# A change to a kernel

A Trainium2 kernel in raw Bass. Each change is traced through the code before it is run; then its result is given, and at the end why.

## The inputs

From the reference program:

~~~python
kernel_name = 'mk_xattn_ffn_d1_seqx_r4_43d380'
~~~

The reference program's inputs, by name, type and shape:

~~~text
x: float32 [4, 512, 512]
ctx_512: float32 [4, 512, 128]
L0_xattn_W_k: float32 [128, 128]
L0_xattn_b_k: float32 [128]
L0_xattn_ln_gamma: float32 [512]
L0_xattn_ln_beta: float32 [512]
L0_ffn_Wg: float32 [8, 512, 512]
L0_ffn_Wu: float32 [8, 512, 512]
L0_ffn_Wd: float32 [8, 512, 512]
L0_ffn_Ga: float32 [2, 512, 64]
L0_ffn_Gb: float32 [2, 64, 512]
L0_ffn_Ua: float32 [2, 512, 64]
L0_ffn_Ub: float32 [2, 64, 512]
L0_ffn_Da: float32 [2, 512, 64]
L0_ffn_Db: float32 [2, 64, 512]
L0_ffn_Wr: float32 [512, 8]
L0_ffn_temperature: float32 [1]
~~~

## The kernel

This version passes the check below. Parts that the changes do not touch are left out, as marked.

~~~python
import math
from contextlib import ExitStack
import concourse.bass as bass
from concourse import mybir
B, S, D = 4, 512, 512
C = 128
E, F, R = 8, 512, 64
P = 128
KT = D // P
FT = F // P
TT = S // P
NBLK = B
LORA_EXPERTS = 2
POSITIONS = E
PLAIN = E - LORA_EXPERTS
PAIRS = ((0, 1), (2, 3))
FIRST_HALF = -1
EARLIER = FT
UNIT_CREDIT = 2
BLOCK_CREDIT = 4
GOLDEN_CENTER = 1.0 / math.e
GOLDEN_LOWER = 0.5 - math.log(4.0 / 3.0)
Z_LOWER = math.log(GOLDEN_LOWER / (1.0 - GOLDEN_LOWER))
Z_UPPER = 2.0 ** -23
SCALE = 512.0 ** -0.5
LN_EPS = 1e-5
SIM_EPS = 1e-6
EPS_OF_VAR = SIM_EPS / SCALE ** 2
# ... lines 29 to 34 stand in the diff
QUADS = [(k, which, m) for k in range(SWAP + 1) for which in (GATE, UP) for m in range(2)] \
    + [(k - (which == DOWN), which, m) for k in range(SWAP + 1, STEPS) for which in (GATE, DOWN, UP) for m in range(2)]
NUMBER = {quad: n for n, quad in enumerate(QUADS)}
FINISHED = [which != DOWN and SWAP < k for k, which, m in QUADS]
FIRST_STORED, LAST_STORED = 4, 4 * SWAP
B11, T1, B22, T2, T3, B21, T4 = range(7)
OPERAND = {1: B11, 5: T1, 6: T2, 3: B22, 2: B21, 7: T3, 4: T4}
BANK_B, BANK_C = 1, 2
COMBO = {1: 2, 2: 3, 3: 7, 4: 1, 5: 4, 6: 5, 7: 6}
C12, C11, C22, C21 = 0, 1, 2, 3
DOWN_ORDER = (0, 2, 1, 3)
LORA_JOBS = ((0, 2), (0, 0), (0, 1), (1, 2), (1, 0), (1, 1))
HALF = S // 2
FIRST, SECOND, WHOLE = slice(0, HALF), slice(HALF, S), slice(0, S)
def xattn_ffn_kernel(nc, x, xT, ctxT, wkT, bk, gamma, beta, wg, wu, wd, loraT, lora, wr, temperature, out):
    fp32 = mybir.dt.float32
    f32r = mybir.dt.float32r
    ALU = mybir.AluOpType
    ACT = mybir.ActivationFunctionType
    AX = mybir.AxisListType
    with ExitStack() as ctx:
        def sb(name, shape, dt=fp32):
            return ctx.enter_context(nc.sbuf_tensor(name, shape, dt))
        def sem(name):
            return ctx.enter_context(nc.semaphore(name))
        arena_at = nc.sbuf_base + (-nc.sbuf_base) % 32
        arena = sb("arena", [P, (32 + 64 + 72 + 16 + 16) * 256])
        KB = 1024
        def at(name, kb, shape, dt=fp32):
            return nc.alloc_sbuf_tensor_at(name, shape, dt, offset=arena_at + int(kb * KB))
        xacc = at("xacc", 0, [P, B * TT * D])
        xT_hi = at("xT_hi", 32, [P, B * KT * S], f32r)
        xn_first = at("xn_first", 48, [P, TT, S])
        xT_lo = at("xT_lo", 64, [P, B * KT * S], f32r)
        first_raw_all = at("first_raw_all", 64, [P, B * KT * S])
        kvT_hi, kvT_lo, outT_hi, outT_lo = (at(name, kb, [P, S], f32r) for name, kb in
                                            (("kvT_hi", 56), ("kvT_lo", 58), ("outT_hi", 60), ("outT_lo", 62)))
        w_raw = at("w_raw", 96, [P, 3, 4, 512])
        w_hi = at("w_hi", 120, [P, 3, 4, 512], f32r)
        w_lo = at("w_lo", 144, [P, 3, 4, 512], f32r)
        mid_hi = at("mid_hi", 168, [P, FT, S], f32r)
        mid_lo = at("mid_lo", 176, [P, FT, S], f32r)
        silu = at("silu", 184, [P, 2, S])
        mid = at("mid", 188, [P, 2, S])
        zt = at("zt", 192, [P, TT, S])
        acc_t = at("acc_t", 0, [P, FT, 2, S])
        rw_rows = at("rw_rows", 24, [P, 2, S])
        down_u2 = at("down_u2", 28, [P, S])
# ... lines 83 to 114 left out
        rw_spill = nc.dram_tensor("rw_spill", [2, TT, E, P], fp32, kind="Internal").ap()
# ... lines 116 to 118 left out
        wr_sb = sb("wr_sb", [P, KT, E])
# ... lines 120 to 123 left out
        wr_split = sb("wr_split", [P, KT, 2 * E], f32r)
        small_ident = sb("small_ident", [2 * E, 2 * E])
        neg_half = sb("neg_half", [P, TT])
        below = sb("below", [P, E, E], mybir.dt.bfloat16)
# ... lines 128 to 138 left out
        z = sb("z", [P, TT, E])
        dist = sb("dist", [P, TT, E])
        tanh_z = sb("tanh_z", [P, TT, E])
        w_zone = sb("w_zone", [P, TT, E])
        fb = sb("fb", [P, TT, E])
        rank = sb("rank", [P, TT, E])
        beats = sb("beats", [P, TT, E, E], mybir.dt.uint8)
        ties = sb("ties", [P, TT, E, E], mybir.dt.uint8)
        rsums = sb("rsums", [P, 2, TT])
        rw = sb("rw", [P, B * TT * E])
# ... lines 149 to 155 left out
        logitsT_early = in_raw(8, 1)[0:2 * E, :]
        logitsT_last = in_raw(4, 1)[0:2 * E, :]
# ... lines 158 to 163 left out
        tiles = ctx.enter_context(nc.psum_tensor("tiles", [P, 4, 512], fp32))
        gate_up = ctx.enter_context(nc.psum_tensor("gate_up", [P, 4, 512], fp32))
# ... lines 166 to 221 left out
        logitsT_mm = sem("logitsT_mm")
        logitsT_read = sem("logitsT_read")
        logits_mm = sem("logits_mm")
        logits_read = sem("logits_read")
# ... lines 226 to 288 left out
        def logitsT_of(a):
            return logitsT_last if a == B - 1 else logitsT_early
# ... lines 291 to 334 left out
        def down_bank(d):
            return tiles[:, 3 * (d % 2), :]
# ... lines 337 to 341 left out
        def gate_bank(j):
            return gate_up[:, 3 * (j % 2), :]
# ... lines 344 to 347 left out
        def _(sp):
# ... lines 349 to 471 left out
            for k in range(1, SWAP + 1):
# ... lines 473 to 498 left out
                if k == SWAP - 1:
                    sp.wait_ge(rw_turned_copied, 1)
                    sp.dma_start(rw_spill.rearrange("b t e p -> (b t e) p"), rw_turned[0:2 * TT * E, :]).then_inc(rw_stored, 16)
# ... lines 502 to 535 left out
        def _(pool):
# ... lines 537 to 544 left out
            nc.gpsimd.affine_select(out=below[:, :, :], in_=below[:, :, :], compare_op=ALU.is_gt, fill=0.0,
                                    base=0, pattern=[[1, E], [-1, E]], channel_multiplier=0).then_inc(masks_made, 1)
            nc.gpsimd.affine_select(out=small_ident[:, :], in_=small_ident[:, :], compare_op=ALU.not_equal, fill=1.0,
                                    base=0, pattern=[[-1, 2 * E]], channel_multiplier=1).then_inc(masks_made, 1)
# ... lines 549 to 607 left out
            def first_expert(n, tokens=WHOLE):
# ... lines 609 to 611 left out
                if tokens == SECOND:
# ... lines 613 to 620 left out
            first_expert(0, SECOND)
# ... lines 622 to 644 left out
        def _(act):
# ... lines 646 to 665 left out
            def unit_silu(n, f, tokens):
# ... lines 667 to 669 left out
                nc.scalar.activation(silu[:, f % 2, tokens], gate_up[:, 2 * (f % 2), tokens], ACT.Silu)\
# ... lines 671 to 684 left out
            def copy_kv(a):
                act.wait_ge(kv_mm, 2 * a + 1)
                act.wait_ge(out_mm, 2 * a)
                nc.scalar.activation(kv, gate_up[:, 2, :].rearrange("p (j d) -> p j d", j=4), ACT.Copy, scale=1.0 / S)\
                  .then_inc(kv_ready, 1)
            def copy_kvT(a):
                act.wait_ge(kv_mm, 2 * a + 2)
                reach(act, sim_mm, a * TT)
                nc.scalar.activation(kvT, gate_up[:, 3, :], ACT.Identity, bias=bk_col[:, 0:1]).then_inc(kvT_ready, 1)
            def copy_outT(a, banks, hs=range(2)):
                for h in hs:
                    act.wait_ge(out_mm, 2 * a + h + 1)
                    nc.scalar.activation(outT[:, h * HALF:(h + 1) * HALF], banks[:, OUT_BANK[h], 0:HALF], ACT.Copy)\
# ... lines 698 to 705 left out
            def router_functions(a):
                act.wait_ge(logits_read, a + 1)
                nc.scalar.activation(tanh_z[:, :, :], z[:, :, :], ACT.Tanh, scale=0.5).then_inc(router_act, 1)
                act.wait_ge(router_act, 4 * a + 1)
                nc.scalar.activation(dist[:, :, :], tanh_z[:, :, :], ACT.Abs, scale=0.5, bias=half_less_center[:, 0:1])\
                  .then_inc(router_act, 1)
                act.wait_ge(router_act, 4 * a + 2)
                nc.scalar.activation(w_zone[:, :, :], dist[:, :, :], ACT.Exp, scale=-1.0 / 0.1).then_inc(router_act, 1)
                nc.scalar.activation(fb[:, :, :], dist[:, :, :], ACT.Exp, scale=-1.0 / 0.3).then_inc(router_act, 1)
# ... lines 715 to 724 left out
                    else:
                        act.wait_ge(transposed, a * TT)
                nc.scalar.activation(xn(a, t), tile_of(a, t), ACT.Identity, scale=rstd[:, 2, t:t + 1], bias=shift[:, t:t + 1])\
                  .then_inc(xn_ready, 1)
            def x_high_part(a, t, bank):
                act.wait_ge(transposed, a * TT + t + 1)
                nc.scalar.activation(block_of(xT_hi, a)[:, :, t * P:(t + 1) * P],
                                     bank.rearrange("p (k i) -> p k i", k=KT), ACT.Copy).then_inc(xT_hi_ready, 1)
            def lora_high_parts(q):
                act.wait_ge(lora_loaded, 80 * q + 80)
                nc.scalar.activation(lora_a_split[:, :], lora_a[:, :], ACT.Copy).then_inc(lora_hi, 1)
                nc.scalar.activation(lora_b_hi[:, :], lora_b[:, :], ACT.Copy).then_inc(lora_hi, 1)
            act.wait_ge(bk_loaded, 16)
            copy_kvT(0)
            copy_outT(0, tiles)
            act.wait_ge(const_loaded, 64)
            nc.scalar.activation(wr_split[:, :, 0:E], wr_sb[:, :, :], ACT.Copy).then_inc(wr_hi_made, 1)
            center_context(1)
            exps(0, PAIRS[0])
            split_first_quarter(0).then_inc(first_hi_made, 1)
            copy_kv(1)
            split_first_quarter(1).then_inc(w_hi_made, 1)
            copy_kvT(1)
            act.wait_ge(gu_loaded[1], 32)
            split_gate_up(0, 1, first_raw)
            copy_outT(1, gate_up, (0,))
            for t in PAIRS[0]:
                normalise(0, t, True, 1)
            copy_outT(1, gate_up, (1,))
            for t in PAIRS[0]:
                x_high_part(0, t, tiles[:, SIM_BANK[t], :])
            act.wait_ge(gu_loaded[2], 32)
            split_gate_up(0, 2, first_raw)
            exps(0, PAIRS[1])
            unit(FIRST_HALF, 0, FIRST)
            split_gate_up(0, 3, first_raw)
            unit(FIRST_HALF, 1, FIRST)
            for t in PAIRS[1]:
                normalise(0, t, True, 2)
            unit(FIRST_HALF, 2, FIRST)
            for t in PAIRS[1]:
                x_high_part(0, t, tiles[:, SIM_BANK[t], :])
            unit(FIRST_HALF, FT - 1, FIRST)
            scores_high_parts(1)
            act.wait_ge(d_loaded, 16)
            split_down(first_raw)
            act.wait_ge(center_made, 1)
            def first_expert(n, more, tokens=WHOLE):
# ... lines 773 to 779 stand in the diff
                if more:
                    copy_kv(n + 2)
                    copy_kvT(n + 2)
                if tokens == SECOND:
                    exps(n + 1, PAIRS[0])
# ... lines 785 to 790 stand in the diff
                    unit_silu(n, 3, tokens)
                    normalise(n + 1, 0, more, n + 3)
                    unit_high_part(n, 3, tokens)
                else:
                    unit(n, 3, tokens)
                    normalise(n + 1, 0, more, n + 3)
                for t in range(1, TT):
                    normalise(n + 1, t, more, n + 3)
                for t in range(TT):
                    x_high_part(n + 1, t, gate_up[:, t, :])
            first_expert(0, True, SECOND)
            first_expert(1, True)
            first_expert(B - 2, False)
            unit(B - 1, 0)
            unit(B - 1, 1)
            router_functions(B - 1)
            def t_high_part(to, source, made):
                act.wait_ge(t_made, made)
                nc.scalar.activation(to, source, ACT.Copy).then_inc(t_hi_made, 1)
            t_high_part(xT_hi[:, KT * S:KT * S + 2 * S], t3_sum[:, :], 2)
            act.wait_ge(logits_mm, B)
            t_high_part(tx_hi[:, 2, :], tx_sum[:, 2, :], 3)
            unit(B - 1, 2)
            def piece_high_part(n):
                if not FINISHED[n]:
                    act.wait_ge(piece_summed[n % 3], 4 * raw_in_slot(n))
                    nc.scalar.activation(piece_hi[n % 3][:, :, :], piece[n % 3][:, 1:8, :], ACT.Copy)\
                       .then_inc(piece_hi_made, 1)
            def wd_high_part(k):
                act.wait_ge(wd_loaded, 16 * plain_step(k) + 16)
                nc.scalar.activation(wd_hi[:, :, :], wd_raw[:, :, :], ACT.Copy).then_inc(wd_hi_made, 1)
            def copy_p1(j):
                act.wait_ge(p_mm[1], j + 1)
                if j % 4 in (1, 2):
                    act.wait_ge(gates_made, 8 * (j // 4) + 4 * (j % 4 - 1) + C11 + 1)
                else:
                    reach(act, mids_made, mids_before(j))
                nc.scalar.activation(gate_up[:, BANK_C, :], gate_bank(j), ACT.Copy).then_inc(s1_made, 1)
            def copy_p5(j):
                act.wait_ge(p_mm[5], j + 1)
                reach(act, c_made[C22], j)
                nc.scalar.activation(p5_sb[:, :], gate_up[:, BANK_B, :], ACT.Copy).then_inc(p5_made, 1)
            def copy_u2(j):
                act.wait_ge(p_mm[6], j + 1)
                reach(act, c_made[C12], j)
                nc.scalar.activation(u2_sb, rows_of(gate_bank(j)), ACT.Copy).then_inc(u2_made, 1)
            def gate_silu(k, m, c):
                j = 4 * k + m
# ... lines 839 to 841 left out
                elif c == C11:
                    act.wait_ge(p_mm[2], j + 1)
                    nc.scalar.activation(gates[m][:, c, :], gate_up[:, BANK_C, :], ACT.Silu).then_inc(gates_made, 1)
# ... lines 845 to 858 left out
            def copy_q1(d):
# ... lines 860 to 862 left out
                nc.scalar.activation(tiles[:, BANK_C, :], down_bank(d), ACT.Copy).then_inc(q_copied, 1)
            def copy_q5(d):
# ... lines 865 to 867 left out
                nc.scalar.activation(down_p5[:, :], tiles[:, BANK_B, :], ACT.Copy).then_inc(q_copied, 1)
# ... lines 869 to 893 left out
            for k in range(SWAP + 1):
# ... lines 895 to 973 left out
                if k == SWAP - 1:
                    act.wait_ge(rw_turned_mm, 1)
                    nc.scalar.activation(rw_turned[0:2 * TT * E, :], tiles[0:2 * TT * E, 0, 0:P], ACT.Copy)\
# ... lines 977 to 1043 left out
        def _(dve):
# ... lines 1045 to 1091 left out
                    nc.vector.bn_stats(bn[:, t, :], tile_of(a, t)).then_inc(bn_done[0], 1)
                spread(0, mv1, a, EPS_OF_VAR, EPS_OF_VAR * LN_EPS)
            def scores_low_parts(a):
                for i, (lo, full, hi) in enumerate(((kvT_lo, kvT, kvT_hi), (outT_lo, outT, outT_hi))):
                    dve.wait_ge(scores_hi, 2 * (a - 1) + i + 1)
                    nc.vector.tensor_tensor(lo[:, :], full, plain(hi[:, :]), ALU.subtract).then_inc(scores_lo, 1)
            def sim_scores(a, logits_of=None):
                for t in range(TT):
                    dve.wait_ge(sim_mm, a * TT + t + 1)
                    if t == 0:
                        dve.wait_ge(var_ready[0], a + 2)
                        set_eps(1, 0, 0.0)
                    if t == TT - 1 and logits_of is not None:
                        read_logits(logits_of, gate_up)
                    nc.vector.bn_stats(bn[:, t, :], tiles[:, SIM_BANK[t], :]).then_inc(bn_done[1], 1)
                spread(1, mv2, a, 1.0, 0.0, plus=0)
                read_scores(range(TT))
            def read_scores(ts):
                for t in ts:
                    nc.vector.scalar_tensor_tensor(zt[:, t, :], tiles[:, SIM_BANK[t], :], mv2[:, t, 0:1], gamma_sb[:, :],
                                                   ALU.subtract, ALU.mult).then_inc(sim_read, 1)
            def sim_norm(a, pair, rstd_count=None):
                dve.wait_ge(rstd_ready[1], a + 2 if rstd_count is None else rstd_count)
                for t in pair:
                    dve.wait_ge(sim_read, a * TT + t + 1)
                    nc.vector.scalar_tensor_tensor(zt[:, t, :], zt[:, t, :], rstd[:, 1, t:t + 1], beta_sb[:, :],
                                                   ALU.mult, ALU.add).then_inc(z_ready, 1)
            def row_maxima(a, pair):
                for t in pair:
                    dve.wait_ge(z_ready, a * TT + t + 1)
                    nc.vector.tensor_reduce(negmax[:, t:t + 1], zt[:, t, :], AX.X, ALU.max, negate=True)\
                      .then_inc(max_ready, 1)
            def add_attention(a, ts=range(TT)):
                for t in ts:
                    dve.wait_ge(exp_done, a * TT + t + 1)
                    nc.vector.reciprocal(rsum[:, t:t + 1], esum[:, t:t + 1]).then_inc(rsum_ready, 1)
                    dve.wait_ge(rsum_ready, a * TT + t + 1)
                    nc.vector.scalar_tensor_tensor(tile_of(a, t), zt[:, t, :], rsum[:, t:t + 1], tile_of(a, t),
                                                   ALU.mult, ALU.add).then_inc(x2_ready, 1)
            def ln2_stats(a):
                dve.wait_ge(x2_ready, a * TT + TT)
                set_eps(2, 0, LN_EPS)
                for t in range(TT):
                    nc.vector.bn_stats(bn[:, t, :], tile_of(a, t)).then_inc(bn_done[2], 1)
                spread(2, mv3, a, 1.0, LN_EPS)
            def read_logitsT(a, banks):
                dve.wait_ge(logitsT_mm, a + 1)
                nc.vector.tensor_scalar(logitsT_of(a), banks[0:2 * E, 2, :], inv_temp[0:2 * E, 0:1], None, ALU.mult)\
# ... lines 1140 to 1146 stand in the diff
                def step(ins):
                    ins.then_inc(router_dve, 1)
                    count[0] += 1
                    dve.wait_ge(router_dve, a * ROUTER_STEPS + count[0])
                def over_experts(v):
                    return v[:, :, None].broadcast_to([P, TT, E])
                dve.wait_ge(logits_read, a + 1)
                dve.wait_ge(router_act, 4 * a + 4)
                step(nc.vector.scalar_tensor_tensor(w_zone[:, :, :], z[:, :, :], Z_LOWER, w_zone[:, :, :],
                                                    ALU.is_ge, ALU.mult))
                step(nc.vector.scalar_tensor_tensor(w_zone[:, :, :], z[:, :, :], Z_UPPER, w_zone[:, :, :],
                                                    ALU.is_le, ALU.mult))
                step(nc.vector.tensor_reduce(rsums[:, 0, :], w_zone[:, :, :], AX.X, ALU.add))
                mine = fb[:, :, :, None].broadcast_to([P, TT, E, E])
                other = fb[:, :, None, :].broadcast_to([P, TT, E, E])
                step(nc.vector.tensor_tensor(beats[:, :, :, :], other, mine, ALU.is_gt))
                step(nc.vector.tensor_tensor(ties[:, :, :, :], other, mine, ALU.is_equal))
                step(nc.vector.tensor_tensor(ties[:, :, :, :], ties[:, :, :, :],
                                             below[:, None, :, :].broadcast_to([P, TT, E, E]), ALU.mult))
                step(nc.vector.tensor_tensor(beats[:, :, :, :], beats[:, :, :, :], ties[:, :, :, :], ALU.add))
                step(nc.vector.tensor_reduce(rank[:, :, :], beats[:, :, :, :], AX.X, ALU.add))
                step(nc.vector.scalar_tensor_tensor(fb[:, :, :], rank[:, :, :], 2.0, fb[:, :, :], ALU.is_lt, ALU.mult))
                step(nc.vector.scalar_tensor_tensor(fb[:, :, :], over_experts(rsums[:, 0, :]), 1e-8, fb[:, :, :],
                                                    ALU.is_lt, ALU.mult))
                step(nc.vector.tensor_tensor(w_zone[:, :, :], w_zone[:, :, :], fb[:, :, :], ALU.add))
                step(nc.vector.tensor_reduce(rsums[:, 1, :], w_zone[:, :, :], AX.X, ALU.add))
                step(nc.vector.tensor_scalar(rsums[:, 1, :], rsums[:, 1, :], 1e-8, None, ALU.max))
                step(nc.vector.reciprocal(rsums[:, 1, :], rsums[:, 1, :]))
                assert count[0] == ROUTER_STEPS
                for first, last, to in ((LORA_EXPERTS, E, 0), (0, LORA_EXPERTS, PLAIN)):
                    ins = nc.vector.tensor_tensor(
                        rw[:, bass.ds(a * TT * E, TT * E)].rearrange("p (t e) -> p t e", t=TT)[:, :, to:to + last - first],
                        w_zone[:, :, first:last], rsums[:, 1, :, None].broadcast_to([P, TT, last - first]), ALU.mult)
                ins.then_inc(rw_ready, 1)
            def unit(n, f, tokens=WHOLE):
                u = n * FT + f + EARLIER
                dve.wait_ge(silu_made, u + 1)
                dve.wait_ge(lo_made, u - 1 + UNIT_CREDIT)
                nc.vector.tensor_tensor(mid[:, f % 2, tokens], silu[:, f % 2, tokens], gate_up[:, 2 * (f % 2) + 1, tokens],
                                        ALU.mult).then_inc(mid_made, 1)
            def accumulate(n, b, s):
                for t in range(TT):
                    dve.wait_ge(down_mm, n * TT + t + 1 + BLOCK_CREDIT)
                    nc.vector.scalar_tensor_tensor(tile_of(b, t), tiles[:, t, :],
                                                   rw[:, bass.ds((b * TT + t) * E + s, 1)], tile_of(b, t),
                                                   ALU.mult, ALU.add).then_inc(acc_done, 1)
            def first_low_part(m, f):
# ... lines 1194 to 1205 left out
            def add_lora(job):
                dve.wait_ge(lora_mm, job + 1)
                for h in range(2):
                    part = lora_w[:, 2 * h:2 * h + 2, :]
                    nc.vector.tensor_tensor(part, part, tiles[:, 2 * h:2 * h + 2, :], ALU.add).then_inc(lora_added, 1)
# ... lines 1211 to 1243 left out
            def combine(k, which, m, c):
                j = 4 * k + 2 * which + m
                target = c_target(k, which, m, c)
                if c == C12:
                    dve.wait_ge(u2_made, j + 1)
                    dve.wait_ge(p_mm[3], j + 1)
                    ins = nc.vector.tensor_tensor(rows_of(target), u2_sb, rows_of(gate_up[:, BANK_B, :]), ALU.add)
# ... lines 1251 to 1255 left out
            def make_mid(k, m, c):
# ... lines 1257 to 1264 left out
                elif c == C11:
                    dve.wait_ge(p_mm[2], j + 1)
                    ins = nc.vector.tensor_tensor(target, gates[m][:, c, :], gate_up[:, BANK_C, :], ALU.mult)
# ... lines 1268 to 1271 left out
            def add_down(k, h):
                b, s = 2 * (k // SWAP) + h, 1 + k % SWAP
                for t in range(TT):
# ... lines 1275 to 1277 left out
                    nc.vector.scalar_tensor_tensor(tile_of(b, t), tiles[:, t, :],
                                                   rw[:, (b * TT + t) * E + s:(b * TT + t) * E + s + 1], tile_of(b, t),
# ... lines 1280 to 1344 left out
            def add_c12(d):
                dve.wait_ge(q_mm, q_done(3, d))
                dve.wait_ge(q_added, q_add("u2", d))
                add_to_turned(d, C12, tiles[:, BANK_B, :])
            def add_c11(d):
# ... lines 1350 to 1352 left out
                add_to_turned(d, C11, tiles[:, BANK_C, :])
# ... lines 1354 to 1362 left out
            def add_turned_back(h):
                dve.wait_ge(acc_loaded, 16)
                for t in range(TT):
                    dve.wait_ge(back_mm, 4 * h + t + 1)
                    nc.vector.tensor_tensor(tile_of(2 + h, t), tile_of(2 + h, t), tiles[:, t, :], ALU.add).then_inc(back_added, 1)
            def lora_b_low_part(job):
                nc.vector.tensor_tensor(lora_b_lo[:, :], lora_b[:, :], plain(lora_b_hi[:, :]), ALU.subtract)\
                  .then_inc(lora_b_split_done, 1)
            first_context_sum()
            dve.wait_ge(ctx_sum_made, 1)
            nc.vector.tensor_scalar(ctx_centered, ctxT_sb, float(S), neg_ctx_sum[:, 0:1], ALU.mult, ALU.add)\
              .then_inc(ctx_centered_made, 1)
            dve.wait_ge(kv_mm, 1)
            nc.vector.tensor_scalar(kv, gate_up[:, 2, :].rearrange("p (j d) -> p j d", j=4), 1.0 / S, None, ALU.mult)\
              .then_inc(kv_ready, 1)
            def scores_of(t):
                return tiles[:, SIM_BANK[t], :]
            def x_of(t):
                return tile_of(0, t)
            half_stats(0, 0, mv1, EPS_OF_VAR, EPS_OF_VAR * LN_EPS, x_of)
            half_stats(1, 0, mv1, EPS_OF_VAR, EPS_OF_VAR * LN_EPS, x_of)
            half_stats(0, 1, mv2, 1.0, 0.0, scores_of, plus=0)
            dve.wait_ge(const_loaded, 64)
            read_scores(PAIRS[0])
            sim_norm(0, PAIRS[0], 1)
            row_maxima(0, PAIRS[0])
            add_attention(0, PAIRS[0])
            half_stats(0, 2, mv3, 1.0, LN_EPS, x_of)
            half_stats(1, 1, mv2, 1.0, 0.0, scores_of, plus=0)
            read_scores(PAIRS[1])
            sim_norm(0, PAIRS[1], 2)
            for t in PAIRS[0]:
                x_low_part(0, t, scores_of(t))
            row_maxima(0, PAIRS[1])
            nc.vector.reciprocal(inv_temp[:, :], temp_sb[:, :]).then_inc(inv_temp_made, 1)
            dve.wait_ge(wr_hi_made, 1)
            nc.vector.tensor_tensor(wr_split[:, :, E:2 * E], wr_sb[:, :, :], plain(wr_split[:, :, 0:E]), ALU.subtract)\
              .then_inc(wr_split_done, 1)
            first_up_low_part(2)
            add_attention(0, PAIRS[1])
            unit(FIRST_HALF, 0, FIRST)
            half_stats(1, 2, mv3, 1.0, LN_EPS, x_of)
            unit(FIRST_HALF, 1, FIRST)
            first_gate_low_part(3)
            first_up_low_part(3)
            unit(FIRST_HALF, 2, FIRST)
            for t in PAIRS[1]:
                x_low_part(0, t, scores_of(t))
            unit(FIRST_HALF, 3, FIRST)
            dve.wait_ge(inv_temp_made, 1)
            dve.wait_ge(w_rest_ready, 2)
            def first_expert(n, more, tokens=WHOLE):
                a = n + 1
# ... lines 1416 to 1422 stand in the diff
                row_maxima(a, PAIRS[0])
                if tokens == WHOLE:
                    unit(n, 1, tokens)
                sim_norm(a, PAIRS[1])
                row_maxima(a, PAIRS[1])
# ... lines 1428 to 1433 stand in the diff
                    ln2_stats(a)
                unit(n, 3, tokens)
                if more:
                    scores_low_parts(a + 1)
                dve.wait_ge(w_gu_ready, 3)
                dve.wait_ge(w_d_ready, 1)
                for t in range(TT):
                    x_low_part(a, t, gate_up[:, t, :])
                router(n)
                dve.wait_ge(rw_ready, n + 1)
                accumulate(n, n, 0)
            first_expert(0, True, SECOND)
            first_expert(1, True)
            first_expert(B - 2, False)
            dve.wait_ge(sim_mm, B * TT)
            x_sum(0, 1, 0)
            x_sum(1, 0, 0)
            dve.wait_ge(sums_made, 2)
            difference(tx_sum[:, 1, :], tx_sum[:, 0, :], tx_sum[:, 1, :])
            unit(B - 1, 0)
            read_logitsT(B - 1, tiles)
            dve.wait_ge(transposed, B * TT)
            x_sum(2, 1, 2)
            dve.wait_ge(sums_made, 3)
            difference(t3_sum[:, :], tx_sum[:, 2, :], tx_sum[:, 0, :])
            unit(B - 1, 1)
            dve.wait_ge(t_made, 2)
            difference(tx_sum[:, 2, :], tx_sum[:, 2, :], tx_sum[:, 1, :])
            read_logits(B - 1, tiles)
            x_sum(0, 0, 2)
            router(B - 1)
            unit(B - 1, 2)
            dve.wait_ge(sums_made, 4)
            dve.wait_ge(t_made, 3)
            difference(tx_sum[:, 0, :], tx_sum[:, 0, :], tx_sum[:, 2, :])
            piece_sums(0)
            t_low_part(1, xT_lo[:, t3], t3_sum[:, :], xT_hi[:, t3])
            t_low_part(2, tx_lo[:, 2, :], tx_sum[:, 2, :], tx_hi[:, 2, :])
            unit(B - 1, 3)
            t_low_part(3, tx_lo[:, 1, :], tx_sum[:, 1, :], tx_hi[:, 1, :])
            piece_low_part(0)
            piece_sums(1)
            t_low_part(4, tx_lo[:, 0, :], tx_sum[:, 0, :], tx_hi[:, 0, :])
            piece_low_part(1)
            dve.wait_ge(rw_ready, B)
            accumulate(B - 1, B - 1, 0)
            def operands_of_first(k):
                combine(k, UP, 0, C12)
# ... lines 1482 to 1698 left out
        def _(pe):
            pe.sem_inc(down_mm, BLOCK_CREDIT)
            def three_passes(dst, w_h, w_l, x_h, x_l, first, last):
                nc.tensor.matmul(dst, w_h, x_h, start=first, stop=False)
                nc.tensor.matmul(dst, w_h, x_l, start=False, stop=False)
                return nc.tensor.matmul(dst, w_l, x_h, start=False, stop=last)
            def project_kv(a):
                pe.wait_ge(ctx_centered_made, a + 1)
                for j in range(4):
                    ins = nc.tensor.matmul(gate_up[:, 2, j * C:(j + 1) * C], ctx_centered[:, j * P:(j + 1) * P], wkT_sb,
                                           start=True, stop=True)
                ins.then_inc(kv_mm, 1)
            def project_kvT(a):
                nc.tensor.matmul(gate_up[:, 3, :], wkT_sb, ctxT_sb, start=True, stop=True).then_inc(kv_mm, 1)
            def transpose_tile(dst, src):
                for k in range(KT):
                    ins = nc.tensor.transpose(dst[:, k * P:(k + 1) * P], src[:, k * P:(k + 1) * P], ident[:, :])
                ins.then_inc(transposed, 1)
            def x_times_kv(a, h, banks):
                if a < 2:
                    pe.wait_ge(xT_half_loaded[h], 16 * a + 16)
                else:
                    pe.wait_ge(xT_loaded, 16 * (a - 1))
                pe.wait_ge(kv_ready, a + 1)
                for j in range(4):
                    ins = nc.tensor.matmul(banks[:, OUT_BANK[h], 0:HALF], kv[:, j, :],
                                           x_cols[:, j, h * HALF:(h + 1) * HALF], start=(j == 0), stop=(j == 3))
                ins.then_inc(out_mm, 1)
            def scores(a, t):
                pe.wait_ge(kvT_ready, a + 1)
                pe.wait_ge(outT_ready, 2 * a + (1 if t < 2 else 2))
                nc.tensor.matmul(tiles[:, SIM_BANK[t], :], outT[:, t * P:(t + 1) * P], kvT, start=True, stop=True)\
                  .then_inc(sim_mm, 1)
            def split_scores(a, t):
                if a == 1:
                    pe.wait_ge(first_scores_lo, 2)
                else:
                    pe.wait_ge(scores_lo, 2 * (a - 1))
                toks = slice(t * P, (t + 1) * P)
                three_passes(tiles[:, SIM_BANK[t], :], outT_hi[:, toks], outT_lo[:, toks], kvT_hi[:, :], kvT_lo[:, :],
                             True, True).then_inc(sim_mm, 1)
            def transpose_x2(a, t, bank):
                pe.wait_ge(xn_ready, a * TT + t + 1)
                transpose_tile(bank, xn(a, t))
            def route(a, banks):
                for k in range(KT):
                    nc.tensor.matmul(banks[0:2 * E, 2, :], wr_split[:, k, :], block_of(xT_hi, a)[:, k, :],
                                     start=(k == 0), stop=False)
                    ins = nc.tensor.matmul(banks[0:2 * E, 2, :], wr_split[:, k, :], block_of(xT_lo, a)[:, k, :],
                                           start=False, stop=(k == KT - 1))
                ins.then_inc(logitsT_mm, 1)
# ... lines 1750 to 1756 stand in the diff
                pe.wait_ge(mid_made, FIRST_HALF * FT + f - 1 + EARLIER + UNIT_CREDIT)
                pe.wait_ge(w_hi_made, f + 1)
                p = f % 2
                cols = slice(f * P, (f + 1) * P)
                x_hi, x_lo = block_of(xT_hi, 0), block_of(xT_lo, 0)
                for m in range(2):
                    dst = gate_up[:, 2 * p + m, FIRST]
                    for k in range(KT):
                        nc.tensor.matmul(dst, w_hi[:, m, k, cols], x_hi[:, k, FIRST], start=(k == 0), stop=False)
                        nc.tensor.matmul(dst, w_hi[:, m, k, cols], x_lo[:, k, FIRST], start=False, stop=False)
                if f < 3:
                    pe.wait_ge(w_gu_ready, f + 1)
                if f >= 2:
                    pe.wait_ge(w_rest_ready, f - 1)
                for m in range(2):
                    for k in range(KT):
                        ins = nc.tensor.matmul(gate_up[:, 2 * p + m, FIRST], w_lo[:, m, k, cols], x_hi[:, k, FIRST],
                                               start=False, stop=(k == KT - 1))
                ins.then_inc(gu_mm, 1)
            def unit(n, b, f, tokens=WHOLE, tiles_made=None):
                pe.wait_ge(mid_made, n * FT + f - 1 + EARLIER + UNIT_CREDIT)
                p = f % 2
                cols = slice(f * P, (f + 1) * P)
                x_hi, x_lo = block_of(xT_hi, b), block_of(xT_lo, b)
                if tiles_made is not None:
                    pe.wait_ge(xT_hi_ready, tiles_made)
                    reach(pe, xT_lo_ready, tiles_made - 2)
                for m in range(2):
                    dst = gate_up[:, 2 * p + m, tokens]
                    for k in range(KT):
                        nc.tensor.matmul(dst, w_hi[:, m, k, cols], x_hi[:, k, tokens], start=(k == 0), stop=False)
                        nc.tensor.matmul(dst, w_lo[:, m, k, cols], x_hi[:, k, tokens], start=False, stop=False)
                if tiles_made is not None:
                    pe.wait_ge(xT_lo_ready, tiles_made)
                for m in range(2):
                    for k in range(KT):
                        ins = nc.tensor.matmul(gate_up[:, 2 * p + m, tokens], w_hi[:, m, k, cols], x_lo[:, k, tokens],
                                               start=False, stop=(k == KT - 1))
                ins.then_inc(gu_mm, 1)
            def down(n, f):
                pe.wait_ge(lo_made, n * FT + f + 1 + EARLIER + UNIT_CREDIT)
                for t in range(TT):
                    if f == 0:
                        pe.wait_ge(acc_done, n * TT + t + 1)
                    toks = slice(t * P, (t + 1) * P)
                    ins = three_passes(tiles[:, t, :], mid_hi[:, f, toks], mid_lo[:, f, toks],
                                       w_hi[:, 2, f, :], w_lo[:, 2, f, :], f == 0, f == FT - 1)
                    if f == FT - 1:
                        ins.then_inc(down_mm, 1)
            def low_rank(job):
# ... lines 1807 to 1812 left out
                for k in range(4):
                    rows = slice(k * P, (k + 1) * P)
                    nc.tensor.matmul(tiles[:, k, :], lora_a_split[:, rows], lora_b_hi[:, :], start=True, stop=False)
                    ins = nc.tensor.matmul(tiles[:, k, :], lora_a_split[:, rows], lora_b_lo[:, :], start=False, stop=True)
# ... lines 1817 to 1846 left out
            def down_quad(d):
# ... lines 1848 to 1856 left out
                down_product(d, 5, tiles[:, BANK_B, :], first=True)
# ... lines 1858 to 1864 left out
                down_product(d, 3, tiles[:, BANK_B, :], last=True)
                down_product(d, 2, tiles[:, BANK_C, :], last=True)
                pe.wait_ge(q_copied, q_copy(6, d))
                down_product(d, 7, down_bank(d))
            def turn_rw():
# ... lines 1870 to 1872 left out
                nc.tensor.transpose(tiles[0:2 * TT * E, 0, 0:P], rw[:, 2 * TT * E:4 * TT * E], late_ident[:, :])\
                  .then_inc(rw_turned_mm, 1)
            def turn_back(h):
                if h == 0:
                    pe.wait_ge(q_added, q_add("c21", 2 * (STEPS - 1 - SWAP) - 1))
                for t in range(TT):
                    if h == 1:
                        pe.wait_ge(back_added, t + 1)
                    for q in range(FT):
                        ins = nc.tensor.transpose(tiles[:, t, q * P:(q + 1) * P], acc_t[:, q, h, t * P:(t + 1) * P],
                                                  late_ident[:, :])
                    ins.then_inc(back_mm, 1)
            def quad(j, pending, down_pending=None):
# ... lines 1886 to 1907 left out
                product(j, 5, gate_up[:, BANK_B, :], first=True)
# ... lines 1909 to 1921 left out
                product(j, 3, gate_up[:, BANK_B, :], last=True)
                if swap:
                    pe.wait_ge(x_again[2], 32)
                product(j, 2, gate_up[:, BANK_C, :], last=True)
# ... lines 1926 to 1933 left out
            def down_half(k, h, pending):
# ... lines 1935 to 1940 left out
                for i, f in enumerate(DOWN_ORDER):
                    pe.wait_ge(mids_lo_made, 8 * plain_step(k) + 2 * i + 2 - h)
                    for t in range(TT):
                        if i == 0 and h == 0 and k == STEPS - 1:
                            pe.wait_ge(back_added, 4 + t + 1)
                        elif i == 0 and r > 0:
                            pe.wait_ge(d_added, 4 * (r - 1) + t + 1)
                        toks = slice(t * P, (t + 1) * P)
                        ins = three_passes(tiles[:, t, :], mids_hi[h][:, f, toks], mids_lo[h][:, f, toks],
                                           wd_hi[:, f, :], wd_lo[:, f, :], i == 0, i == FT - 1)
                        if i == FT - 1:
                            ins.then_inc(d_mm, 1)
                    if i == 0 and pending is not None:
                        fourth(pending)
            pe.wait_ge(zeros_made, 1)
            for i in range(8):
                nc.tensor.matmul(gate_up[:, 0, 0:P], zt[:, 0, 0:P], zt[:, 0, 0:P], start=True, stop=True)
            pe.wait_ge(wk_loaded, 16)
            pe.wait_ge(ctx_loaded, 16)
            project_kv(0)
            project_kvT(0)
            for h in range(2):
                x_times_kv(0, h, tiles)
                for t in PAIRS[h]:
                    scores(0, t)
            project_kv(1)
            project_kvT(1)
            for h in range(2):
                x_times_kv(1, h, gate_up)
            pe.wait_ge(masks_made, 3)
            for t in PAIRS[0]:
                pe.wait_ge(sim_read, t + 1)
                transpose_x2(0, t, tiles[:, SIM_BANK[t], :])
            pe.wait_ge(outT_ready, 4)
            pe.wait_ge(kvT_ready, 2)
            pe.wait_ge(w_gu_ready, 1)
            unit(FIRST_HALF, 0, 0, FIRST, 2)
            for f in range(1, FT):
                if f == FT - 1:
                    for t in PAIRS[1]:
                        pe.wait_ge(sim_read, t + 1)
                        transpose_x2(0, t, tiles[:, SIM_BANK[t], :])
                first_half_unit(f)
            def first_expert(n, more, tokens=WHOLE):
                a = n + 1
                unit(n, n, 0, tokens, n * TT + TT)
                pe.wait_ge(wr_split_done, 1)
                pe.wait_ge(mid_made, n * FT + EARLIER + UNIT_CREDIT)
                route(n, gate_up)
                pe.wait_ge(acc_done, n * TT + BLOCK_CREDIT)
                split_scores(a, 0)
# ... lines 1992 to 1999 stand in the diff
                    pe.wait_ge(mid_made, n * FT + 2 + EARLIER + UNIT_CREDIT)
                    pe.wait_ge(ctx_loaded, 16 * a + 32)
                    project_kv(a + 1)
                    project_kvT(a + 1)
# ... lines 2004 to 2013 stand in the diff
                down(n, 1)
                pe.wait_ge(mid_made, a * FT + EARLIER + UNIT_CREDIT)
                for t in range(TT):
                    transpose_x2(a, t, gate_up[:, t, :])
                down(n, 2)
                down(n, 3)
            first_expert(0, True, SECOND)
            first_expert(1, True)
            first_expert(B - 2, False)
            unit(B - 1, B - 1, 0, tiles_made=B * TT)
            pe.wait_ge(acc_done, (B - 1) * TT + BLOCK_CREDIT)
            route(B - 1, tiles)
            unit(B - 1, B - 1, 1)
            logits(B - 1, tiles)
            unit(B - 1, B - 1, 2)
            unit(B - 1, B - 1, 3)
            pe.wait_ge(logits_read, B)
            for f in range(FT):
                down(B - 1, f)
            pe.wait_ge(mid_made, EARLIER + B * FT + UNIT_CREDIT)
            for k in range(SWAP + 1):
                j = 4 * k
                if k == 0:
                    quad(j, False)
                    quad(j + 1, True)
                    quad(j + 2, True)
                elif k == SWAP:
                    down_half(k - 1, 0, j - 1)
                    quad(j, False)
                    down_half(k - 1, 1, j)
                    quad(j + 1, False)
                    quad(j + 2, True)
                else:
                    quad(j, True)
                    down_half(k - 1, 0, j)
                    quad(j + 1, False)
                    down_half(k - 1, 1, j + 1)
                    quad(j + 2, False)
                if k < len(LORA_JOBS):
                    low_rank(k)
                if k == SWAP - 1:
                    turn_rw()
                quad(j + 3, True)
            for k in range(SWAP + 1, STEPS):
                j, d = 4 * k, 2 * (k - SWAP - 1)
                quad(j, True)
                quad(j + 1, True)
                down_quad(d)
# ... lines 2062 to 2099 left out
~~~

## The check

Each version is built for the chip and then run in the instruction-level simulator with its race detector on. The run must end, and the outputs must be finite and agree with the reference within bounds. A version can fail by a data race, a semaphore race, a deadlock, NaN or inf, wrong values, a read of memory that it has not written, or a refusal by the build. The simulator fills memory that was never written with NaN and refuses most reads of bytes that still belong to an earlier tile.

## Change 1, to the kernel above

~~~diff
--- before.py
+++ after.py
@@ -29,6 +29,7 @@
 ROUTER_STEPS = 14
 OUT_BANK = [0, 1]
 SIM_BANK = [2, 3, 0, 1]
+LOGITS_BANK = 3
 STEPS = 2 * (POSITIONS - 1)
 SWAP = POSITIONS - 1
 GATE, UP, DOWN = 0, 1, 2
@@ -773,7 +774,8 @@
                 if more:
                     center_context(n + 2)
                 unit(n, 0, tokens)
-                router_functions(n)
+                if not more:
+                    router_functions(n)
                 unit(n, 1, tokens)
                 if tokens == WHOLE:
                     exps(n + 1, PAIRS[0])
@@ -785,6 +787,7 @@
                 exps(n + 1, PAIRS[1])
                 if more:
                     copy_outT(n + 2, tiles)
+                    router_functions(n)
                     scores_high_parts(n + 2)
                 unit(n, 2, tokens)
                 if tokens == SECOND:
@@ -1140,7 +1143,7 @@
                   .then_inc(logitsT_read, 1)
             def read_logits(a, banks):
                 dve.wait_ge(logits_mm, a + 1)
-                nc.vector.tensor_reduce(z[:, :, :], banks[:, 3, 0:TT * 2 * E].rearrange("p (t h e) -> p t e h", t=TT, h=2),
+                nc.vector.tensor_reduce(z[:, :, :], banks[:, LOGITS_BANK, 0:TT * 2 * E].rearrange("p (t h e) -> p t e h", t=TT, h=2),
                                         AX.X, ALU.add).then_inc(logits_read, 1)
             def router(a):
                 count = [0]
@@ -1416,7 +1419,7 @@
                 x_stats(a)
                 unit(n, 0, tokens)
                 read_logitsT(n, gate_up)
-                sim_scores(a, logits_of=n)
+                sim_scores(a, logits_of=None if more else n)
                 if tokens == SECOND:
                     unit(n, 1, tokens)
                 sim_norm(a, PAIRS[0])
@@ -1428,6 +1431,9 @@
                 add_attention(a)
                 if tokens == SECOND:
                     ln2_stats(a)
+                if more:
+                    read_logits(n, tiles)
+                if tokens == SECOND:
                     unit(n, 2, tokens)
                 else:
                     unit(n, 2, tokens)
@@ -1750,7 +1756,7 @@
             def logits(a, banks):
                 pe.wait_ge(logitsT_read, a + 1)
                 for t in range(TT):
-                    ins = nc.tensor.transpose(banks[:, 3, t * 2 * E:(t + 1) * 2 * E], logitsT_of(a)[:, t * P:(t + 1) * P],
+                    ins = nc.tensor.transpose(banks[:, LOGITS_BANK, t * 2 * E:(t + 1) * 2 * E], logitsT_of(a)[:, t * P:(t + 1) * P],
                                               small_ident[:, :])
                 ins.then_inc(logits_mm, 1)
             def first_half_unit(f):
@@ -1992,8 +1998,9 @@
                 split_scores(a, 1)
                 split_scores(a, 2)
                 split_scores(a, 3)
-                logits(n, gate_up)
-                pe.wait_ge(logits_read, n + 1)
+                if not more:
+                    logits(n, gate_up)
+                    pe.wait_ge(logits_read, n + 1)
                 unit(n, n, 1, tokens)
                 unit(n, n, 2, tokens)
                 if more:
@@ -2004,10 +2011,12 @@
                     pe.wait_ge(sim_read, a * TT + TT)
                     for h in range(2):
                         x_times_kv(a + 1, h, tiles)
+                    logits(n, tiles)
                     pe.wait_ge(kvT_ready, a + 2)
                 unit(n, n, 3, tokens)
                 if more:
                     pe.wait_ge(outT_ready, 2 * a + 4)
+                    pe.wait_ge(logits_read, n + 1)
                 pe.wait_ge(w_d_ready, 1)
                 pe.wait_ge(sim_read, a * TT + TT)
                 down(n, 0)
~~~

### Trace

1. The hunks in order.
- Constants: `LOGITS_BANK = 3` is added.
- ACT `first_expert`, after `unit(n, 0, tokens)`: `router_functions(n)` stays there only when `more` is false (n = 2).
- ACT, after `copy_outT(n + 2, tiles)`: `router_functions(n)` is placed there for n = 0 and 1. It touches z, tanh_z, dist, half_less_center, w_zone, fb, and semaphores logits_read and router_act.
- DVE `read_logits`: the literal 3 becomes `LOGITS_BANK`.
- DVE `sim_scores`: `logits_of` becomes None for n = 0 and 1.
- DVE after `add_attention(a)`: `read_logits(n, tiles)` is added for n = 0 and 1. The `tokens == SECOND` branch is split in two.
- PE `logits`: the literal 3 becomes `LOGITS_BANK`.
- PE `first_expert`: `logits(n, gate_up)` and `pe.wait_ge(logits_read, n + 1)` before unit 1 now exist only for n = 2.
- PE later: for n = 0 and 1, `logits(n, tiles)` follows `x_times_kv`, and the wait on logits_read precedes `down(n, 0)`.

2. `LOGITS_BANK` is 3, the value of both replaced literals. The calls for n = 2 and for B - 1 = 3 are therefore unchanged: gate_up bank 3 at n = 2, tiles bank 3 at the last block. Operand shapes, the transpose output dtype and the engines stay as they were. DVE reading PSUM and TensorE writing PSUM are both legal by the Trainium skill's PSUM page.

3. New tenant of tiles bank 3. Take n = 0, a = 1. `SIM_BANK = [2, 3, 0, 1]` places scores of t = 1 in bank 3. Could `logits(0, tiles)` overwrite scores that DVE still needs? PE first executes `pe.wait_ge(sim_read, a * TT + TT)`, which is 8, and sim_read counts the four `read_scores` instructions of block 1 after the four of block 0. DVE's bn_stats reads of the same bank were issued earlier on DVE, a strict FIFO queue, and their result mv2 feeds `read_scores`. For n = 1 the wait is 12. The bank is free in both cases.

4. Neighbours of the new bank use. `x_times_kv(a + 1, h, tiles)` uses `OUT_BANK = [0, 1]`, so ACT's `copy_outT(n + 2, tiles)` reads banks 0 and 1 while bank 3 belongs to logits. The next write to bank 3 is in `down(n, 0)` at t = 3, and it follows `pe.wait_ge(logits_read, n + 1)`. That access is guarded.

5. Can the moved waits form a cycle? At n = 0, PE reaches `logits(0, tiles)` after units 1 and 2, `project_kv(2)` with mid_made >= 8 (0 + 2 + 4 + 2), and sim_read >= 8. DVE produces unit 1 and the score reads before `add_attention(1)`, without needing logits. `add_attention` waits exp_done, which ACT produces in `exps(n + 1, PAIRS[1])`, before the new `router_functions`. DVE then reads logits and raises logits_read to 1. ACT, waiting in `router_functions(0)` for logits_read >= 1, goes on. PE's `unit(n, n, 3)` needs mid_made 0 + 2 + 6 = 8, already met. DVE's `unit(n, 2)` needs ACT's silu of unit 2, which follows `router_functions` and `scores_high_parts`; neither needs that later DVE work in the printed lines. No cycle appears. At n = 1 with WHOLE, DVE performs unit 1 between `row_maxima(a, PAIRS[0])` and `sim_norm(a, PAIRS[1])`, also before `add_attention`.

6. Router data. ACT rewrites tanh_z, dist, w_zone and fb only after logits_read >= n + 1. DVE reaches that `read_logits` after the previous `router(n - 1)`, whose end is waited through `dve.wait_ge(rw_ready, n + 1)` of the earlier trip. `router(n)` still waits router_act >= 4n + 4. The values and counts hold: four increments per block, in the same order.

7. The removed pair on PE needs its own check: what else did the old block protect? Before the change PE ran `route(n, gate_up)`, the scores, then `logits(n, gate_up)`, whose first line is `pe.wait_ge(logitsT_read, a + 1)`, and then waited on logits_read. Only after these did `unit(n, n, 1)` start. The route output is `banks[0:2 * E, 2, :]`, partitions 0 to 15 of gate_up bank 2, all 512 columns. DVE reads it in `read_logitsT(n, gate_up)`: `banks[0:2 * E, 2, :]` with `.then_inc(logitsT_read, 1)`.

8. What does `unit(n, n, 1)` write? p = 1, so dst is `gate_up[:, 2, tokens]` for m = 0 and `gate_up[:, 3, tokens]` for m = 1, the first matmul with `start=(k == 0)`. At n = 0 tokens is SECOND, so columns 256 to 511 of bank 2, all partitions. At n = 1 it is all 512 columns. Both overlap the logitsT area that DVE reads.

9. Does any remaining wait order DVE's read before that write? For n = 0 the PE sequence after route is: acc_done >= 4 (0 + BLOCK_CREDIT), `split_scores(1, 0..3)` with first_scores_lo >= 2, then unit 1 with `pe.wait_ge(mid_made, n * FT + f - 1 + EARLIER + UNIT_CREDIT)` = 0 + 0 + 4 + 2 = 6. That same value 6 was already waited before `route(n, gate_up)`. Before route is even issued it is met, so it says nothing about a read that follows route.

10. Test of the scores waits. first_scores_lo concerns the hi/lo split of kvT and outT for block 1; its producer is left out. In the printed DVE `first_expert`, nothing between `read_logitsT(n, gate_up)` and `sim_scores` increments it. For n = 1, a = 2, the wait is scores_lo >= 2, produced by `scores_low_parts(a + 1)` in DVE's trip n = 0, before trip 1's `read_logitsT`. acc_done >= 8 at n = 1 comes from `accumulate(0, 0, 0)`, again earlier. So at n = 1 every PE wait between route and unit 1 is satisfied by events older than the read. Only `logitsT_read` or something after it in DVE order would serve, and the next such wait on PE comes after units 1 and 2.

11. Could even mid_made of the current expert's unit 0 help? DVE issues `unit(n, 0, tokens)` before `read_logitsT(n, gate_up)`, so that increment would still precede the read. It is not waited for by unit 1 in any case. DVE waits `logitsT_mm` >= n + 1, which orders the read after route but not before PE's later matmuls. Twelve score matmuls lie between, which is only time.

12. Consequence. A TensorE write and a VectorE read touch gate_up bank 2, partitions 0 to 15, unordered. The Trainium skill's PSUM page describes a TensorE write against a VectorE read in one bank and quadrant as a collision unless software separates them. If the write wins, the logits are wrong too, but the unordered access comes first. n = 2 keeps the old pair and is sound.

13. logitsT_early, `in_raw(8, 1)`, now lives longer, until the later `logits(n, tiles)`. Its overlay and the writers of that raw area are left out, so nothing is drawn from it.

14. Weighing: the new use of tiles bank 3 closes by sim_read before and logits_read after, and no wait cycle is seen. The lost ordering is present for n = 0 and n = 1 on every schedule: PE's unit 1 may overwrite gate_up bank 2 while `read_logitsT` has not finished. The forecast is a data race on PSUM, reported by the race detector before any value comparison.

Verdict before the run: it fails with a data race (chance of passing: 4 in 100).

### Result

The version failed with a data race.

~~~text
PsumBankConflict: PSUM bank conflict (core 0): DVE READ(gate_up) and the earlier PE WRITE(gate_up) both use PSUM bank 6, partitions 0-31, and nothing orders them: the earlier instruction is PE instruction #202 and engine DVE is only synchronized with PE instructions through #182.
Prior Instruction I-5384 :  PE Matmult out=[dt.float32@gate_up_set+1280:[[2048, 128], [1, 256]]] in=[dt.float32r@xT_hi_50_set+1792:[[8192, 128], [1, 256]], dt.float32r@w_lo_60_set+1664:[[6144, 128], [1, 128]]] start_tensor_calc=False stop_tensor_calc=False tile_size=(128, 128) tile_position=(0, 0) 
Current Instruction I-2514 : DVE TensorScalarPtr wait:S[logitsT_mm]>=1 out=[dt.float32@w_raw_58_set+4096:[[6144, 16], [1, 512]]] in=[dt.float32@gate_up_set+1024:[[2048, 16], [1, 512]], dt.float32@inv_temp_set:[[1, 16], [1, 1]]] op0=AluOpType.mult reverse0=False op1=AluOpType.bypass reverse1=False apply_transpose=False is_tensor_scalar_addr=False is_scalar_tensor_tensor=False is_tensor_tensor_scan=False negate_second_output=False  update:S[logitsT_read]++1
~~~

## Trying a fix

Step 9 found this fault. PE #202 is the Matmult of unit 1 at `gate_up_set+1280`; the DVE read at +1024 is `read_logitsT(0, gate_up)`, synchronized only through #182. PE must wait for `logitsT_read` before unit 1 when `more` is true, leaving `logits(n, tiles)` deferred.

~~~diff
--- before.py
+++ after.py
@@ -2002,4 +2002,6 @@
                     logits(n, gate_up)
                     pe.wait_ge(logits_read, n + 1)
+                else:
+                    pe.wait_ge(logitsT_read, n + 1)
                 unit(n, n, 1, tokens)
                 unit(n, n, 2, tokens)
~~~

The new wait reaches n + 1 only when `read_logitsT` completes, so unit 1 follows the read of bank 2 for n = 0 and n = 1. DVE reaches that read after unit 0 and `logitsT_mm`, both already supplied by PE, so no cycle forms. The count is unchanged. The remaining risk is the longer life of `logitsT_early` in `w_raw`, whose other users are left out; a pass is still the likelier outcome. Chance of passing: 82 in 100.

The patched version passed the check.

The pass confirms that waiting for `logitsT_read` before unit 1 removes the reported conflict; the patched version was not run on a chip. The patch cures the fault and keeps the deferred `logits(n, tiles)`. For n = 0 and n = 1, PE's unit 1 now starts only after DVE's `read_logitsT`, and so also after DVE's `unit(n, 0, tokens)` in front of it. By the printed lines the wait could stand anywhere between `route(n, gate_up)` and unit 1; no other place was run.

## Why change 1 failed

The deciding rule, in both the message and the Trainium skill's PSUM page, is that a PE write and a DVE read in one bank and quadrant must be ordered. Before the change, the first line of `logits` supplied that order ahead of unit 1. A chip would be exposed too: overlapping accesses raise `PSUM_COLLISION` and can return wrong data, and a write that lands first destroys the logits.

The trace in hindsight. The forecast was right, and steps 7 to 10 decided it. Recounting gives 0 + 1 - 1 + 4 + 2 = 6 for unit 1 at n = 0, 8 for acc_done at n = 1, and twelve score matmuls.

Step 10 left the producer of first_scores_lo unseen. The message settles that for n = 0: no order exists. It reports only the n = 0 pair, so the same gap at n = 1 rests on the printed code. The doubt in step 13 about `in_raw(8, 1)` and the closures in steps 3 to 6 concern code that the patched version keeps, and its pass shows no fault there in the simulator.

To carry over. When a change moves a call that contains a wait past later writers on the same engine, list which accesses that inner wait ordered, and check that every write now ahead of it is still ordered, by some wait, after the reads it must follow; in PSUM that includes another engine's access to the same bank and quadrant.
